# A change to a kernel

A Trainium2 kernel in raw Bass. Each change is traced through the code before it is run; then its result is given, and at the end why.

## The inputs

From the reference program:

~~~python
kernel_name = 'mk_seq_preln_d1_jaxref_r4_84cfb2'
~~~

The reference program's inputs, by name, type and shape:

~~~text
L0_attn_x: float32 [16, 512, 256]
L0_attn_qkv_w: float32 [256, 768]
L0_attn_qkv_b: float32 [768]
L0_attn_proj_w: float32 [256, 256]
L0_attn_proj_b: float32 [256]
L0_attn_norm1_g: float32 [256]
L0_attn_norm1_b: float32 [256]
L0_attn_norm2_g: float32 [256]
L0_attn_norm2_b: float32 [256]
L0_attn_fc1_w: float32 [256, 1024]
L0_attn_fc1_b: float32 [1024]
L0_attn_fc2_w: float32 [1024, 256]
L0_attn_fc2_b: float32 [256]
L0_ffn_alpha: float32 []
L0_ffn_w_gate: float32 [256, 8]
L0_ffn_b_gate: float32 [8]
L0_ffn_W1m: float32 [256, 1024]
L0_ffn_b1m: float32 [1024]
L0_ffn_W2m: float32 [1024, 256]
L0_ffn_b2m: float32 [256]
L0_ffn_W1e: float32 [8, 256, 1024]
L0_ffn_b1e: float32 [8, 1024]
L0_ffn_W2e: float32 [8, 1024, 256]
L0_ffn_b2e: float32 [8, 256]
~~~

## The kernel

This version passes the check below. Parts that the changes do not touch are left out, as marked.

~~~python
from contextlib import ExitStack
import concourse.bass as bass
# ... lines 3 to 9 stand in the diff
    def op(self, engine, kind, index, make, waits=(), dma=False, apart=False):
        if kind is not None:
            self.per[kind] = self.per.get(kind, 0) + (16 if dma else 1)
            assert (kind, index) not in self.count, (kind, index)
            self.count[(kind, index)] = self.per[kind]
        self.ops.append((self.stage, engine, kind, make, list(waits), 16 if dma else 1, apart))
    def emit(self, name, engine, sems, row_of, last=False):
        for stage, eng, kind, make, waits, amount, apart in self.ops:
            if eng != name or stage not in row_of:
                continue
            row = row_of[stage]
# ... lines 21 to 28 left out
            for k, at in least.items():
                engine.wait_ge(sems[k], row * self.per[k] + at)
# ... lines 31 to 33 left out
            if kind is not None:
                made.then_inc(sems[kind], amount)
# ... lines 36 to 38 left out
def before(kind, index):
    return ((kind, index), Back(1))
def beside(kind, index):
    return ((kind, index), Back(-1))
def build(nc, x, qkv_w, qkv_b, proj_w, proj_b, g1, b1, g2, b2, fc1_w, fc1_b, fc2_w, fc2_b,
          alpha, w_gate, b_gate, W1m, b1m, W2m, b2m, W1e, b1e, W2e, b2e, out):
    f32, f32r, u32 = mybir.dt.float32, mybir.dt.float32r, mybir.dt.uint32
    ALU, ACT, AX = mybir.AluOpType, mybir.ActivationFunctionType, mybir.AxisListType
    ROWS, T, D = x.shape
    HID = fc1_w.shape[1]
    E = w_gate.shape[1]
    KD, KH, NT = D // P, HID // P, T // P
    HD, RAD = 16, 7
    HS = 4
    QB = P // HS
    NB = T // QB
    KW = 48
    G = 2
    UB = NB // 2
    NP_ = UB // 2
    LEFT = 8
    ZW = LEFT + T + 26
    NCH = 3 * KH
    NX = 2 * KH
    RING = 4
    with ExitStack() as ctx:
        def sb(name, shape, dt=f32):
            return ctx.enter_context(nc.sbuf_tensor(name, shape, dt))
        def pair(name, shape):
            return [sb(f"{name}_hi", shape, f32r), sb(f"{name}_lo", shape, f32r)]
        wqkv = pair("wqkv", [P, KD, 3 * D])
# ... lines 70 to 74 left out
        CW = KD * P + D
        raw = sb("raw", [P, RING, CW])
        wx = pair("wx", [P, RING, CW])
        xin = sb("xin", [P, NT, D])
        y = sb("y", [P, NT, D])
        sx = sb("sx", [P, NT, D])
        acc = sb("acc", [P, NT, D])
        tm = sb("tm", [P, NT, D])
        zT = pair("zT", [P, KD, ZW])
        z3 = pair("z3", [P, KD, T])
        zf = sb("zf", [P, T])
        kT = sb("kT", [P, ZW])
        qm = sb("qm", [P, 2, UB, HS * QB])
        kb = sb("kb", [P, 2, UB, G * KW])
        vb = sb("vb", [P, NB // 2, KD * G, P])
# ... lines 90 to 118 stand in the diff
        idx = sb("idx", [1, 8], u32)
        idf = sb("idf", [1, 2])
        tw = sb("tw", [1, 4])
        al = sb("al", [1, 2])
# ... lines 123 to 129 stand in the diff
        psA = ctx.enter_context(nc.psum_tensor("psA", [P, 4, 512], f32))
        oE, oM = 0, E * KH
        oF = oM + KH
        oQK = oF + KH
# ... lines 134 to 137 left out
        def three(eng, dst, a, b, start, stop):
            for n, (u, v) in enumerate(((0, 0), (0, 1), (1, 0))):
                last = eng.matmul(dst, a[u], b[v], start=start and n == 0, stop=stop and n == 2)
            return last
        freed = {b: None for b in range(4)}
        def use(bank, readers):
            freed[bank] = readers
        def bankwait(bank):
            return [(("bank", bank), Back(1))] if freed[bank] is None else list(freed[bank])
        def ffn_weights(n):
# ... lines 148 to 154 left out
                return sp.dma_start(raw[:, s, KD * P:], W2e[bass.ds(ex, 1), m * P:(m + 1) * P, :].rearrange("a p n -> p (a n)"))
            free = [("w_hi", n - RING), ("w_lo", n - RING)] if n >= RING else [before("w_hi", NX - RING + n), before("w_lo", NX - RING + n)]
            op("sp", f"raw{s}", (n, 0), load1, free, dma=True)
            op("sp", f"raw{s}", (n, 1), load2, dma=True)
# ... lines 159 to 178 stand in the diff
            waits = [("z3_lo", 1)] if m == 0 else []
            if m >= KH:
                waits += [("w_lo", m - KH)]
            waits += [("gelu", m - 2)] if m >= 2 else [before("gelu", NCH - 2 + m)]
            def mm(pe, r, m=m):
                for k in range(KD):
                    last = three(pe, psB[:, m % 2, :], w1[k], [z[:, k, :] for z in z3], k == 0, k == KD - 1)
                return last
# ... lines 187 to 210 stand in the diff
            f, j = divmod(m, KH)
            waits = [("h_lo", m)]
            if j == 0:
                waits += [("acc", (f - 1, 1))] if f else [before("acc", (2, 1))]
            def mm(pe, r, j=j, m=m):
                for i in range(NT):
                    a = [h[:, q % 2, i * P:(i + 1) * P] for h in hr]
                    last = three(pe, psB[:, 2 + i // 2, (i % 2) * D:(i % 2 + 1) * D], a, w2,
                                 j == 0 and i % 2 == 0, j == KH - 1 and i % 2 == 1)
                return last
            op("pe", "down", m, mm, waits)
            if j == KH - 1:
                for h in range(2):
                    waits = [("down", m)] + ([("acc", (f - 1, h))] if f else [("acc0", 0)])
                    c = bc[:, 3 * E + f:3 * E + f + 1]
                    sl = acc[:, 2 * h:2 * h + 2, :].rearrange("p i n -> p (i n)")
                    op("dve", "acc", (f, h), lambda v, r, h=h, c=c, sl=sl: v.scalar_tensor_tensor(
                        sl, psB[:, 2 + h, :], c, sl, ALU.mult, ALU.add), waits)
        regs = {}
        def route_load():
            def load(sp, row):
                for e in range(2):
                    regs[e] = sp.value_load(idx[0:1, e:e + 1], min_val=0, max_val=E - 1)
            op("sp", None, None, lambda sp, row: load(sp, row), [("idx", 0)], apart=True)
# ... lines 235 to 244 stand in the diff
            for k in range(2):
                op("dve", "b1t", k, lambda v, r, k=k: v.tensor_tensor(
                    b1t[:, :, :], smallT[:, oE:oE + E * KH].rearrange("p (e c) -> p c e", e=E),
                    bc[:, k * E:(k + 1) * E].unsqueeze(1).to_broadcast([P, KH, E]), ALU.mult),
                   [("bc", 0)] + ([("b1x", 0)] if k else []))
                op("dve", "b1x", k, lambda v, r, k=k: v.tensor_reduce(b1x[:, k, :], b1t[:, :, :], AX.X, ALU.add),
# ... lines 251 to 257 stand in the diff
               [("route2", 0), before("store", 0), ("x2", 1)])
            use(b, [before("acc0", 0)])
        def stats(n, src, ready):
            for i in range(NT):
# ... lines 262 to 297 stand in the diff
        def transposes(kind, c, bank, waits):
            def mm(pe, r):
                for i in range(NT):
                    last = pe.transpose(psA[:, bank, i * P:(i + 1) * P], tm[:, i, c * P:(c + 1) * P], ident[:, :])
                return last
            op("pe", kind, c, mm, waits + bankwait(bank))
# ... lines 304 to 312 left out
        def split_plain(kind, c, bank, src_key, dst, off, free, accum=None):
# ... lines 314 to 319 left out
            use(bank, [(kind + "_lo", c)])
        def tr1(c):
            transposes("tr1", c, 2 + c, [("z", (0, NT - 1))])
# ... lines 323 to 361 stand in the diff
                for j in range(2):
                    base = LEFT - RAD + (4 * n + j) * QB
                    for k in range(KD):
                        last = three(pe, psA[:, bank, j * D:(j + 1) * D], [z[:, k, base:base + P] for z in zT],
                                     [w[:, k, 2 * D:] for w in wqkv], k == 0, k == KD - 1)
                return last
            op("pe", "val", n, mm, [("t1_lo", 1)] + bankwait(bank))
            for j in range(2):
                i = 2 * n + j
                kc = 0 if i == 0 else 2 if i == NB // 2 - 1 else 1
                for s in range(2):
                    rows = slice(64 * s, 64 * s + 64)
# ... lines 374 to 381 left out
        def score(u, b0):
            th = u % 2
            for h in range(2):
                bank = b0 + h
                def mm(pe, r, h=h, bank=bank):
                    for j in range(4):
                        b = 4 * h + j
                        dst = psA[:, bank, 0:4 * G * KW].rearrange("p (g b k) -> p g b k", g=G, k=KW)[:, :, place(j), :]
                        last = pe.matmul(dst, qm[:, th, b, :], kb[:, th, b, :].rearrange("p (g k) -> p g k", g=G),
                                         start=True, stop=True)
                    return last
                op("pe", "score", (u, h), mm, [("qm", (u, HS - 1)), ("kb", (u, 1))] + bankwait(bank))
# ... lines 394 to 401 left out
        def shift(u):
            th, s = u % 2, unit_scores(u)
            op("dve", "smax", u, lambda v, r: v.tensor_reduce(smax[:, th, :], s, AX.X, ALU.max), [("masked", (u, 1))])
            op("dve", "shift", u, lambda v, r: v.tensor_tensor(
                s, s, smax[:, th, :].unsqueeze(2).to_broadcast([P, UB * G, KW]), ALU.subtract), [("smax", u)])
        def exp(u):
            s = unit_scores(u)
# ... lines 409 to 417 stand in the diff
                bank = b0 + g
                def mm(pe, r, g=g, bank=bank):
                    for j in range(NP_):
                        last = pe.transpose(psA[:, bank, j * P:(j + 1) * P], pr[:, th, j // 2, g, 2 * (j % 2):2 * (j % 2) + 2, :].rearrange("p b k -> p (b k)"), ident[:, :])
                    return last
                op("pe", "trp", (u, g), mm, [("exp", u)] + bankwait(bank))
# ... lines 424 to 427 left out
        def attend(u, b0):
            c, th = divmod(u, 2)
            for g in range(G):
                bank = b0 + g
                def mm(pe, r, g=g, bank=bank):
                    for j in range(NP_):
                        last = pe.matmul(psA[:, bank, j * P:(j + 1) * P], pT[:, g, j, :],
                                         vb[:, th * NP_ + j, c * G + g, :], start=True, stop=True)
                    return last
                op("pe", "av", (u, g), mm, [("pT", (u, g)), ("vb", (NB // 2 - 1, 1))] + bankwait(bank))
# ... lines 438 to 453 left out
        def project(b0):
            for h in range(2):
                bank = b0 + h
                def mm(pe, r, h=h, bank=bank):
                    for j in range(2):
                        i = 2 * h + j
                        for k in range(KD):
                            last = three(pe, psA[:, bank, j * D:(j + 1) * D],
                                         [z[:, k, LEFT + i * P:LEFT + (i + 1) * P] for z in zT],
                                         [w[:, k, :] for w in wproj], k == 0, k == KD - 1)
                    return last
                op("pe", "proj", h, mm, [("tA_lo", 1)] + bankwait(bank))
                sl = y[:, 2 * h:2 * h + 2, :].rearrange("p i n -> p (i n)")
                op("dve", "x1", h, lambda v, r, bank=bank, sl=sl: v.tensor_tensor(sl, sl, psA[:, bank, :], ALU.add),
                   [("proj", h), ("yb", 0)])
# ... lines 469 to 475 stand in the diff
                sx[:, :, :], sx[:, :, :], bfc2[:, :].unsqueeze(1).to_broadcast([P, NT, D]), ALU.add), [("sx", 0)])
# ... lines 477 to 484 stand in the diff
                    zT, LEFT, [("proj", 1)], ("t2_lo", 0) if c else ("t1_lo", 1))
        def mlp_up(m):
            def mm(pe, r):
                for k in range(KD):
                    last = three(pe, psA[:, m % 2, :], [w[:, k, m * P:(m + 1) * P] for w in wf1],
                                 [z[:, k, LEFT:LEFT + T] for z in zT], k == 0, k == KD - 1)
                return last
# ... lines 492 to 499 stand in the diff
                for i in range(NT):
                    a = [h[:, q % 2, i * P:(i + 1) * P] for h in hr]
                    last = three(pe, psA[:, 2 + i // 2, (i % 2) * D:(i % 2 + 1) * D], a, [w[:, m, :] for w in wf2],
                                 m == 0 and i % 2 == 0, m == KH - 1 and i % 2 == 1)
                return last
            op("pe", "mdown", m, mm, [("mh_lo", m)] + (bankwait(2) + bankwait(3) if m == 0 else []))
            if m == KH - 1:
                for h in range(2):
                    sl = sx[:, 2 * h:2 * h + 2, :].rearrange("p i n -> p (i n)")
                    op("dve", "x2", h, lambda v, r, h=h, sl=sl: v.tensor_tensor(sl, sl, psA[:, 2 + h, :], ALU.add),
                       [("mdown", KH - 1), ("sxb", 0)])
# ... lines 511 to 522 stand in the diff
        def router(bank):
            def mm(pe, r):
                for k in range(KD):
                    last = pe.matmul(psA[0:1, bank, 0:E], msum[:, k:k + 1], wg[:, k, :], start=k == 0, stop=k == KD - 1)
                return last
            op("pe", "router", 0, mm, [("z3_hi", 1)] + bankwait(bank))
# ... lines 529 to 580 left out
        def weights(a, b):
            def f():
                for n in range(a, b):
                    s = n % RING
                    _, dst, _ = pieces[n]
                    op("sp", f"praw{s}", n, lambda sp, r, n=n: sp.dma_start(raw_piece(n), pieces[n][0]),
                       [("p_lo", n - RING)] if n >= RING else [], dma=True)
                    op("act", "p_hi", n, lambda a, r, n=n, dst=dst: a.activation(dst[0], raw_piece(n), ACT.Copy), [(f"praw{s}", n)])
                    op("dve", "p_lo", n, lambda v, r, n=n, dst=dst: v.tensor_tensor(
                        dst[1], raw_piece(n), dst[0].bitcast(f32), ALU.subtract), [("p_hi", n)])
            start_steps.append(f)
            return f
        def ready(n):
            def f():
                op("pe", None, None, lambda pe, r: None, [("p_lo", n - 1)])
            start_steps.append(f)
            return f
# ... lines 598 to 625 stand in the diff
        route_steps = (route_load, route_bcast, route_bias)
        def run_steps(s):
            for f in steps.get(s, ()):
                p.stage = "route" if f in route_steps else "start" if f in start_steps else "attn"
# ... lines 630 to 632 left out
        for q in range(len(order) + 2):
            if q < len(order):
                kind, m = order[q]
                if kind == "f":
                    p.stage = "ffn"
                    while loads < NX and loads < m + RING + 1:
                        ffn_weights(loads)
# ... lines 640 to 647 stand in the diff
                    mlp_up(m)
            if q >= 2:
# ... lines 650 to 655 stand in the diff
                (ffn_hidden if kind == "f" else mlp_hidden)(m, q)
            if q == 26:
                p.stage = "attn"
                op("sp", "xload", 0, lambda sp, r: sp.dma_start(
# ... lines 660 to 676 left out
                    engine.sem_inc(sems[k], p.per[k])
        def runs(engine, name):
            p.emit(name, engine, sems, {"start": 0, "attn": 0})
            with engine.Fori(0, ROWS - 1) as i:
                p.emit(name, engine, sems, {"route": i, "ffn": i, "attn": i + 1})
            p.emit(name, engine, sems, {"route": ROWS - 1, "ffn": ROWS - 1}, last=True)
        block = ctx.enter_context(nc.Block())
        @block.sync
        def _(sp):
            prime(sp, "sp")
            sp.dma_start(xin[:, :, :], x[0, :, :].rearrange("(i p) n -> p i n", p=P)).then_inc(start["x"], 16)
            rows = [(b1e.rearrange("e (c p) -> (e c) p", p=P), oE, E * KH), (b1m.rearrange("(c p) -> c p", p=P), oM, KH),
                    (fc1_b.rearrange("(c p) -> c p", p=P), oF, KH), (qkv_b.rearrange("(c p) -> c p", p=P)[0:2 * KD, :], oQK, 2 * KD),
                    (g1.rearrange("(c p) -> c p", p=P), oG1, KD), (b1.rearrange("(c p) -> c p", p=P), oB1, KD),
# ... lines 691 to 704 stand in the diff
        @block.gpsimd
        def _(g):
            prime(g, "pool")
            n = 0
            def link(ins):
                nonlocal n
                n += 1
                ins.then_inc(start["pool"], 1)
                g.wait_ge(start["pool"], n)
# ... lines 714 to 720 stand in the diff
                v = band[QB * h:QB * h + QB, :]
                link(g.affine_select(out=v, in_=v, compare_op=ALU.is_ge, fill=-1e30, base=0, pattern=[[1, KW]], channel_multiplier=-1))
                link(g.affine_select(out=v, in_=v, compare_op=ALU.is_ge, fill=-1e30, base=2 * RAD, pattern=[[-1, KW]], channel_multiplier=1))
            link(g.memset(hmask[:, :], 1.0))
            for h in range(2):
                v = hmask[64 * h:64 * h + 64, :]
                link(g.affine_select(out=v, in_=v, compare_op=ALU.is_ge, fill=0.0, base=0, pattern=[[-HD, HS]], channel_multiplier=1))
                link(g.affine_select(out=v, in_=v, compare_op=ALU.is_ge, fill=0.0, base=HD - 1, pattern=[[HD, HS]], channel_multiplier=-1))
# ... lines 729 to 735 stand in the diff
            assert n == N_POOL, n
        @block.vector
        def _(v):
# ... lines 739 to 744 left out
            v.wait_ge(start["rows"], 16 * 8)
            v.tensor_scalar(rrow[:, 3 * E:3 * E + 1], al[:, 0:1], 0.1, 1.0, ALU.max, ALU.min).then_inc(start["dve"], 1)
            v.wait_ge(start["dve"], len(zeros) + 1)
            v.tensor_scalar(al[:, 1:2], rrow[:, 3 * E:3 * E + 1], -1.0, 1.0, ALU.mult, ALU.add).then_inc(start["dve"], 1)
            v.wait_ge(start["dve"], len(zeros) + 2)
            v.wait_ge(start["smallP"], 1)
            v.tensor_copy(smallT[:, :], psA[:, 0, 0:NSM]).then_inc(start["smallT"], 1)
            v.wait_ge(start["smallT"], 1)
            v.wait_ge(start["x"], 16)
            v.wait_ge(start["pool"], N_POOL)
            runs(v, "dve")
        @block.scalar
        def _(a):
            prime(a, "act")
            a.wait_ge(start["smallT"], 1)
            a.wait_ge(start["dve"], len(zT) * 2 + 5)
            runs(a, "act")
        @block.tensor
        def _(pe):
            prime(pe, "pe")
            pe.wait_ge(start["small"], 16 * 8)
            pe.wait_ge(start["pool"], N_POOL)
            pe.transpose(psA[:, 0, 0:NSM], small[:, :], ident[0:NSM, 0:NSM]).then_inc(start["smallP"], 1)
            pe.wait_ge(start["smallT"], 1)
            pe.wait_ge(start["rows"], 16 * 8)
# ... lines 770 to 791 left out
~~~

## The check

Each version is built for the chip and then run in the instruction-level simulator with its race detector on. The run must end, and the outputs must be finite and agree with the reference within bounds. A version can fail by a data race, a semaphore race, a deadlock, NaN or inf, wrong values, a read of memory that it has not written, or a refusal by the build. The simulator fills memory that was never written with NaN and refuses most reads of bytes that still belong to an earlier tile. The race detector takes semaphore waits and drains, with what follows from them, as order. Queue order serves between TensorE's matmuls and transposes, except in the row-tile case below; on another engine it does not order a compute instruction's write after an earlier compute instruction's read, whatever the distance. It also counts as data races, when nothing orders them, two engines on one PSUM bank and 32-partition quadrant, reads included; two matmuls from different row tiles of one tiling mode into one bank and quadrant; and two Pool instructions in which different Q7 cores both read or both write the same 16 partitions, the cores being counted from each operand's start partition. A wait on an engine's compute instruction covers its earlier compute instructions. Most reads of SBUF or PSUM bytes last written under another tensor's name are refused, padding included.

## Change 1, to the kernel above

~~~diff
--- before.py
+++ after.py
@@ -3,7 +3,7 @@
 from concourse import mybir
 P = 128
 EPS = 1e-5
-N_POOL = 23
+N_POOL = 22
 class Plan:
     def __init__(self):
         self.ops, self.count, self.per, self.stage, self.final = [], {}, {}, None, {}
@@ -90,29 +90,30 @@
         pr = sb("pr", [P, 2, 2, G, 4, 64])
         pT = sb("pT", [P, G, NP_, P])
         smax = sb("smax", [P, 2, UB * G])
-        ssum = sb("ssum", [P, 2, UB * G])
         rinv = sb("rinv", [P, 4, 2, G, 4])
-        hf = sb("hf", [P, 2, T])
+        hf = sb("hf", [P, 3, T])
         hr = pair("hr", [P, 2, T])
         ident = sb("ident", [P, P])
         band = sb("band", [P, KW])
         hmask = sb("hmask", [P, HS])
-        ones = sb("ones", [1, P])
+        one = sb("one", [1, 1])
+        ones = one[:, :].to_broadcast([1, P])
         keep = sb("keep", [P, 3])
         bv = sb("bv", [P, D])
         bproj = sb("bproj", [P, D])
         bfc2 = sb("bfc2", [P, D])
         b2all = sb("b2all", [E + 1, D])
         NSM = E * KH + 2 * KH + 2 * KD + 4 * KD
-        small = sb("small", [NSM, P])
+        small = pT[0:NSM, 0, 0, :]
         smallT = sb("smallT", [P, NSM])
         wg = sb("wg", [P, KD, E])
         bg = sb("bg", [1, E])
         iota = sb("iota", [1, E])
-        mhalf = sb("mhalf", [P, NT])
+        mhalf = sb("mhalf", [P, 2 * NT])
         st = sb("st", [P, NT, 6])
         mv = sb("mv", [P, 3, NT, 2])
-        rs = sb("rs", [P, 6, NT])
+        ve = sb("ve", [P, 2 * NT])
+        rs = sb("rs", [P, 4 * NT])
         msum = sb("msum", [P, KD])
         lg = sb("lg", [1, E])
         m8 = sb("m8", [1, 8])
@@ -123,7 +124,7 @@
         NR = 3 * E + 3
         rrow = sb("rrow", [1, NR])
         bc = sb("bc", [P, NR])
-        cb = sb("cb", [E + 1, P])
+        cb = sb("cb", [E + 1, 1])
         b1x = sb("b1x", [P, 2, KH])
         b1t = sb("b1t", [P, KH, E])
         psB = ctx.enter_context(nc.psum_tensor("psB", [P, 4, 512], f32))
@@ -159,20 +160,20 @@
         def ffn_split(n):
             s = n % RING
             free = ("down", KH + n - RING) if n >= RING else before("down", NCH - RING + n)
-            op("act", "w_hi", n, lambda a, r, s=s: a.activation(wx[0][:, s, :], raw[:, s, :], ACT.Copy),
-               [(f"raw{s}", (n, 1)), free])
-            op("dve", "w_lo", n, lambda v, r, s=s: v.tensor_tensor(wx[1][:, s, :], raw[:, s, :], wx[0][:, s, :].bitcast(f32), ALU.subtract),
+            op("pool", "w_hi", n, lambda g, r, s=s: g.tensor_scalar(wx[0][:, s, :], raw[:, s, :], 1.0, 0.0, ALU.mult, ALU.add),
+               [(f"raw{s}", (n, 1)), free], apart=True)
+            op("pool", "w_lo", n, lambda g, r, s=s: g.tensor_tensor(wx[1][:, s, :], raw[:, s, :], wx[0][:, s, :].bitcast(f32), ALU.subtract),
                [("w_hi", n)])
         def chunk_weights(m):
             if m < KH:
                 return ([[w[:, k, m * P:(m + 1) * P] for w in wm1] for k in range(KD)], [w[:, m, :] for w in wm2])
             s = (m - KH) % RING
             return ([[w[:, s, k * P:(k + 1) * P] for w in wx] for k in range(KD)], [w[:, s, KD * P:] for w in wx])
-        def h_split(kinds, m, pos, up_key, src, func, bias, h_free, t_free):
-            op("act", kinds[0], m, lambda a, r: a.activation(hf[:, pos, :], src, func, bias=bias), [up_key] + t_free)
-            op("act", kinds[1], m, lambda a, r: a.activation(hr[0][:, pos, :], hf[:, pos, :], ACT.Copy),
+        def h_split(kinds, m, pos, fpos, up_key, src, func, bias, h_free, t_free):
+            op("act", kinds[0], m, lambda a, r: a.activation(hf[:, fpos, :], src, func, bias=bias), [up_key] + t_free)
+            op("act", kinds[1], m, lambda a, r: a.activation(hr[0][:, pos, :], hf[:, fpos, :], ACT.Copy),
                [(kinds[0], m)] + h_free)
-            op("dve", kinds[2], m, lambda v, r: v.tensor_tensor(hr[1][:, pos, :], hf[:, pos, :], hr[0][:, pos, :].bitcast(f32), ALU.subtract),
+            op("dve", kinds[2], m, lambda v, r: v.tensor_tensor(hr[1][:, pos, :], hf[:, fpos, :], hr[0][:, pos, :].bitcast(f32), ALU.subtract),
                [(kinds[1], m)])
         def ffn_up(m):
             w1, _ = chunk_weights(m)
@@ -187,24 +188,24 @@
             op("pe", "up", m, mm, waits)
         SPLIT = 19
         order = [("f", m) for m in range(SPLIT)] + [("m", m) for m in range(KH)] + [("f", m) for m in range(SPLIT, NCH)]
-        def ring_free(q):
-            me = order[q][0]
-            prev, m = order[q - 2]
-            if me == "f" and prev == "f":
-                return ([("down", m)], [("h_lo", m)]) if q >= 2 else ([before("down", m)], [before("h_lo", m)])
-            if me == "m" and prev == "m":
-                return [("mdown", m)], [("mh_lo", m)]
+        def ring_free(q, depth, ffn_kind, mlp_kind):
+            me, m = order[q]
+            prev, n = order[q - depth]
             if me == "m":
-                return [before("down", m)], [before("h_lo", m)]
-            own = order[q - 2 - KH][1]
-            return [beside("mdown", m), ("down", own)], [beside("mh_lo", m), ("h_lo", own)]
+                return [(mlp_kind, n)] if prev == "m" else [before(ffn_kind, n)]
+            own = [(ffn_kind, m - depth)] if m >= depth else []
+            if q < depth:
+                return [before(ffn_kind, NCH - depth + q)]
+            return [beside(mlp_kind, n)] + own if prev == "m" else [(ffn_kind, n)]
+        def hidden_free(q):
+            return ring_free(q, 2, "down", "mdown"), ring_free(q, 3, "h_lo", "mh_lo")
         def ffn_hidden(m, q):
             if m < KH:
                 bias = smallT[:, oM + m:oM + m + 1]
             else:
                 bias = b1x[:, (m - KH) // KH, m % KH:m % KH + 1]
-            h_free, t_free = ring_free(q)
-            h_split(("gelu", "h_hi", "h_lo"), m, q % 2, ("up", m), psB[:, m % 2, :], ACT.Gelu_apprx_tanh, bias,
+            h_free, t_free = hidden_free(q)
+            h_split(("gelu", "h_hi", "h_lo"), m, q % 2, q % 3, ("up", m), psB[:, m % 2, :], ACT.Gelu_apprx_tanh, bias,
                     h_free, t_free + ([("b1x", 1)] if m == KH else []))
         def ffn_down(m, q):
             _, w2 = chunk_weights(m)
@@ -235,10 +236,10 @@
         def route_bcast():
             b = 0
             def mm(pe, r):
-                pe.matmul(psA[:, b, 0:NR], ones[:, :], rrow[:, :], start=True, stop=True)
-                return pe.matmul(psA[0:E + 1, b, 256:256 + P], rrow[:, 2 * E:3 * E + 1], ones[:, :], start=True, stop=True)
+                pe.matmul(psA[:, b, 0:NR], ones, rrow[:, :], start=True, stop=True)
+                return pe.matmul(psA[0:E + 1, b, 256:257], rrow[:, 2 * E:3 * E + 1], one[:, :], start=True, stop=True)
             op("pe", "route1", 0, mm, [("rrow", 6), ("bank", b)])
-            op("dve", "cb", 0, lambda v, r: v.tensor_copy(cb[:, :], psA[0:E + 1, b, 256:256 + P]),
+            op("dve", "cb", 0, lambda v, r: v.tensor_copy(cb[:, :], psA[0:E + 1, b, 256:257]),
                [("route1", 0), before("route2", 0)])
             op("dve", "bc", 0, lambda v, r: v.tensor_copy(bc[:, :], psA[:, b, 0:NR]), [before("acc", (2, 1)), before("b1x", 1)])
             use(b, [before("bc", 0)])
@@ -251,7 +252,7 @@
                    [("b1t", k), before("gelu", NCH - 1)])
         def route_bias():
             b = 1
-            op("pe", "route2", 0, lambda pe, r: pe.matmul(psA[:, b, 0:D], cb[:, :], b2all[:, :], start=True, stop=True),
+            op("pe", "route2", 0, lambda pe, r: pe.matmul(psA[:, b, 0:D], cb[:, :].to_broadcast([E + 1, P]), b2all[:, :], start=True, stop=True),
                [("cb", 0), ("bank", b)])
             op("dve", "acc0", 0, lambda v, r: v.tensor_tensor(
                 acc[:, :, :], sx[:, :, :], psA[:, b, 0:D].unsqueeze(1).to_broadcast([P, NT, D]), ALU.add),
@@ -262,36 +263,30 @@
                 op("dve", "st", (n, i), lambda v, r, i=i: v.bn_stats(st[:, i, :], src[:, i, :]),
                    (ready[i] if i < len(ready) else []) + ([("mv", (n - 1, i))] if n else [before("mv", (2, i))]))
                 op("dve", "mv", (n, i), lambda v, r, i=i, n=n: v.bn_aggr(mv[:, n, i, :], st[:, i, :]),
-                   [("st", (n, i))] + ([before("rp", (6, 8, 10)[n])] if i == 0 else []), apart=True)
-        rp = [0]
-        def pool_small(dst, a, b_, o, extra=()):
-            n = rp[0]
-            rp[0] += 1
-            op("pool", "rp", n, lambda g, r: g.tensor_tensor(dst, a, b_, o),
-               ([("rp", n - 1)] if n else []) + list(extra))
-        def rstd(n, last_reader):
-            var = mv[:, n, :, 1]
-            pool_small(rs[:, 2 * n, :], var, epst[:, :], ALU.add, [("mv", (n, NT - 1))] + last_reader)
-            pool_small(rs[:, 2 * n + 1, :], rs[:, 2 * n, :], mhalf[:, :], ALU.pow)
-        epst = sb("epst", [P, NT])
-        rn = sb("rn", [P, 3, NT])
+                   [("st", (n, i))] + ([before("rstd", n)] if i == 0 else []), apart=True)
+        def power(n, adds, free):
+            w = len(adds) * NT
+            at = (0, 2 * NT, 3 * NT)[n]
+            for j, (a_, b_) in enumerate(adds):
+                op("pool", "vare", (n, j), lambda g, r, j=j, a_=a_, b_=b_: g.tensor_scalar(
+                    ve[:, j * NT:(j + 1) * NT], mv[:, n, :, 1], a_, b_, ALU.mult, ALU.add),
+                   [("mv", (n, NT - 1)), ("rstd", n - 1) if n else before("rstd", 2)], apart=True)
+            op("pool", "rstd", n, lambda g, r: g.tensor_tensor(rs[:, at:at + w], ve[:, 0:w], mhalf[:, 0:w], ALU.pow),
+               [("vare", (n, len(adds) - 1))] + free)
+            return rs[:, at:at + w]
         def norm1_stats():
             stats(0, xin, [[before("xload", 0)]])
-            rstd(0, [before("y", NT - 1)])
-            r0, v0 = rs[:, 1, :], mv[:, 0, :, 1]
-            pool_small(rn[:, 0, :], v0, r0, ALU.mult)
-            pool_small(rn[:, 0, :], rn[:, 0, :], r0, ALU.mult)
-            pool_small(rn[:, 0, :], rn[:, 0, :], epst[:, :], ALU.add)
-            pool_small(rn[:, 1, :], rn[:, 0, :], mhalf[:, :], ALU.pow)
-            pool_small(rn[:, 2, :], rn[:, 1, :], r0, ALU.mult)
-        def norm1_apply():
+        def norm1_power():
+            power(0, [(1.0, EPS), (1.0 + EPS, EPS * EPS)], [before("y", NT - 1), before("z", (0, NT - 1))])
+        def norm1_z():
             for i in range(NT):
                 op("dve", "z", (0, i), lambda v, r, i=i: v.tensor_scalar(
-                    tm[:, i, :], xin[:, i, :], mv[:, 0, i, 0:1], rn[:, 2, i:i + 1], ALU.subtract, ALU.mult),
-                   [("rp", 6), before("tr3", 1)] if i == 0 else [])
+                    tm[:, i, :], xin[:, i, :], mv[:, 0, i, 0:1], rs[:, NT + i:NT + i + 1], ALU.subtract, ALU.mult),
+                   [("rstd", 0), before("tr3", 1)] if i == 0 else [])
+        def norm1_y():
             for i in range(NT):
                 op("dve", "y", i, lambda v, r, i=i: v.tensor_scalar(
-                    y[:, i, :], xin[:, i, :], mv[:, 0, i, 0:1], rs[:, 1, i:i + 1], ALU.subtract, ALU.mult),
+                    y[:, i, :], xin[:, i, :], mv[:, 0, i, 0:1], rs[:, i:i + 1], ALU.subtract, ALU.mult),
                    [before("sx", 0)] if i == 0 else [])
             op("pool", "yb", 0, lambda g, r: g.tensor_tensor(
                 y[:, :, :], y[:, :, :], bproj[:, :].unsqueeze(1).to_broadcast([P, NT, D]), ALU.add), [("y", NT - 1)])
@@ -323,39 +318,41 @@
             zf_free = ("t1_lo", 0) if c else before("t2_lo", 1)
             split_T("t1", c, 2 + c, ("tr1", c), smallT[:, oG1 + c:oG1 + c + 1], smallT[:, oB1 + c:oB1 + c + 1],
                     zT, LEFT, [before("mup", KH - 1)], zf_free)
-        def qk(c):
-            for which, bank in ((1, 0), (0, 1)):
-                col = which * D + c * P
-                def mm(pe, r, bank=bank, col=col):
-                    for k in range(KD):
-                        last = three(pe, psA[:, bank, :], [w[:, k, col:col + P] for w in wqkv],
-                                     [z[:, k, LEFT:LEFT + T] for z in zT], k == 0, k == KD - 1)
-                    return last
-                op("pe", "qk", (c, which), mm, [("t1_lo", 1)] + bankwait(bank))
-                j = which * KD + c
-                bias = smallT[:, oQK + j:oQK + j + 1]
-                if which == 1:
-                    op("act", "kT", c, lambda a, r, bank=bank, bias=bias: a.activation(
-                        kT[:, LEFT:LEFT + T], psA[:, bank, :], ACT.Identity, bias=bias),
-                       [("qk", (c, 1)), ("kb", (1, 1)) if c else before("kb", (3, 1))])
-                    use(bank, [("kT", c)])
+        def project_qk(c, which, bank):
+            col = which * D + c * P
+            def mm(pe, r):
+                for k in range(KD):
+                    last = three(pe, psA[:, bank, :], [w[:, k, col:col + P] for w in wqkv],
+                                 [z[:, k, LEFT:LEFT + T] for z in zT], k == 0, k == KD - 1)
+                return last
+            op("pe", "qk", (c, which), mm, [("t1_lo", 1)] + bankwait(bank))
+        def keys(c):
+            project_qk(c, 1, 0)
+            j = KD + c
+            op("act", "kT", c, lambda a, r: a.activation(
+                kT[:, LEFT:LEFT + T], psA[:, 0, :], ACT.Identity, bias=smallT[:, oQK + j:oQK + j + 1]),
+               [("qk", (c, 1)), ("kb", (1, 1)) if c else before("kb", (3, 1))])
+            use(0, [("kT", c)])
             for th in range(2):
                 u = 2 * c + th
                 for g in range(G):
                     rows = slice(64 * g, 64 * g + 64)
-                    base = LEFT - RAD + th * UB * QB
-                    win = bass.AP(kT[rows, base:base + 1].tensor, kT[rows, base:base + 1].offset,
-                                  [kT[rows, base:base + 1].ap[0], [QB, UB], [1, KW]])
+                    first = kT[rows, LEFT - RAD + th * UB * QB:LEFT - RAD + th * UB * QB + 1]
+                    win = bass.AP(first.tensor, first.offset, [first.ap[0], [QB, UB], [1, KW]])
                     op("act", "kb", (u, g), lambda a, r, th=th, g=g, rows=rows, win=win: a.activation(
                         kb[rows, th, :, g * KW:(g + 1) * KW], win, ACT.Copy),
                        [("kT", c), ("score", (u - 2, 1)) if c else before("score", (u + 2, 1))])
-                for s in range(HS):
-                    op("dve", "qm", (u, s), lambda v, r, th=th, s=s, c=c: v.tensor_scalar(
-                        qm[:, th, :, s * QB:(s + 1) * QB],
-                        psA[:, 1, th * UB * QB:(th + 1) * UB * QB].rearrange("p (b q) -> p b q", q=QB),
-                        smallT[:, oQK + c:oQK + c + 1], hmask[:, s:s + 1], ALU.add, ALU.mult),
-                       [("qk", (c, 0)), ("score", (u - 2, 1)) if c else before("score", (u + 2, 1))])
-            use(1, [("qm", (2 * c + 1, HS - 1))])
+        def queries(c):
+            project_qk(c, 0, 1)
+        def query_blocks(u):
+            c, th = divmod(u, 2)
+            for s in range(HS):
+                op("dve", "qm", (u, s), lambda v, r, s=s: v.tensor_scalar(
+                    qm[:, th, :, s * QB:(s + 1) * QB],
+                    psA[:, 1, th * UB * QB:(th + 1) * UB * QB].rearrange("p (b q) -> p b q", q=QB),
+                    smallT[:, oQK + c:oQK + c + 1], hmask[:, s:s + 1], ALU.add, ALU.mult),
+                   [("qk", (c, 0)), ("score", (u - 2, 1)) if c else before("score", (u + 2, 1))])
+            use(1, [("qm", (u, HS - 1))])
         def values(n):
             bank = 2 + n % 2
             def mm(pe, r):
@@ -409,9 +406,9 @@
             op("act", "exp", u, lambda a, r: a.activation(s, s, ACT.Exp), [("shift", u)])
         def sums(u):
             th, s = u % 2, unit_scores(u)
-            op("dve", "ssum", u, lambda v, r: v.tensor_reduce(ssum[:, th, :], s, AX.X, ALU.add), [("exp", u)])
+            op("dve", "ssum", u, lambda v, r: v.tensor_reduce(smax[:, th, :], s, AX.X, ALU.add), [("exp", u)])
             op("dve", "rinv", u, lambda v, r: v.reciprocal(
-                rinv[:, u, :, :, :].rearrange("p t g b -> p (t g b)"), ssum[:, th, :]), [("ssum", u)])
+                rinv[:, u, :, :, :].rearrange("p t g b -> p (t g b)"), smax[:, th, :]), [("ssum", u)])
         def probT(u, b0):
             th = u % 2
             for g in range(G):
@@ -469,7 +466,8 @@
                 use(bank, [("x1", h)])
         def norm2_stats():
             stats(1, y, [[("x1", 0)], [], [("x1", 1)], []])
-            rstd(1, [before("z", (1, NT - 1))])
+            power(1, [(1.0, EPS)], [before("z", (1, NT - 1))])
+        def shortcut():
             op("pool", "sx", 0, lambda g, r: g.tensor_tensor(sx[:, :, :], xin[:, :, :], y[:, :, :], ALU.add),
                [("x1", 1), before("acc0", 0)])
             op("pool", "sxb", 0, lambda g, r: g.tensor_tensor(
@@ -477,8 +475,8 @@
         def norm2_apply():
             for i in range(NT):
                 op("dve", "z", (1, i), lambda v, r, i=i: v.tensor_scalar(
-                    tm[:, i, :], y[:, i, :], mv[:, 1, i, 0:1], rs[:, 3, i:i + 1], ALU.subtract, ALU.mult),
-                   [("rp", 8), ("trA", 1)] if i == 0 else [])
+                    tm[:, i, :], y[:, i, :], mv[:, 1, i, 0:1], rs[:, 2 * NT + i:2 * NT + i + 1], ALU.subtract, ALU.mult),
+                   [("rstd", 1), ("trA", 1)] if i == 0 else [])
         def tr2(c, bank):
             transposes("tr2", c, bank, [("z", (1, NT - 1))])
             split_T("t2", c, bank, ("tr2", c), smallT[:, oG2 + c:oG2 + c + 1], smallT[:, oB2 + c:oB2 + c + 1],
@@ -492,8 +490,8 @@
             op("pe", "mup", m, mm, [("t2_lo", 1)] + bankwait(m % 2))
             use(m % 2, [("mgelu", m)])
         def mlp_hidden(m, q):
-            h_free, t_free = ring_free(q)
-            h_split(("mgelu", "mh_hi", "mh_lo"), m, q % 2, ("mup", m), psA[:, m % 2, :], ACT.Gelu,
+            h_free, t_free = hidden_free(q)
+            h_split(("mgelu", "mh_hi", "mh_lo"), m, q % 2, q % 3, ("mup", m), psA[:, m % 2, :], ACT.Gelu,
                     smallT[:, oF + m:oF + m + 1], h_free, t_free)
         def mlp_down(m, q):
             def mm(pe, r):
@@ -511,12 +509,12 @@
                     use(2 + h, [("x2", h)])
         def norm3_stats():
             stats(2, sx, [[("x2", 0)], [], [("x2", 1)], []])
-            rstd(2, [before("z", (2, NT - 1))])
+            power(2, [(1.0, EPS)], [before("z", (2, NT - 1))])
         def norm3_apply():
             for i in range(NT):
                 op("dve", "z", (2, i), lambda v, r, i=i: v.tensor_scalar(
-                    tm[:, i, :], sx[:, i, :], mv[:, 2, i, 0:1], rs[:, 5, i:i + 1], ALU.subtract, ALU.mult),
-                   [("rp", 10), ("tr2", 1)] if i == 0 else [])
+                    tm[:, i, :], sx[:, i, :], mv[:, 2, i, 0:1], rs[:, 3 * NT + i:3 * NT + i + 1], ALU.subtract, ALU.mult),
+                   [("rstd", 2), ("tr2", 1)] if i == 0 else [])
         def tr3(c, bank):
             transposes("tr3", c, bank, [("z", (2, NT - 1))])
             split_plain("z3", c, bank, ("tr3", c), z3, 0, [before("up", NCH - 1), before("router", 0)], msum[:, c:c + 1])
@@ -598,28 +596,30 @@
         def both(f, *args):
             return lambda: [f(*a) for a in args]
         steps = {
-            -1: [route_load, weights(0, 4), norm1_stats],
-            1: [route_bcast],
-            2: [norm1_apply, route_bias],
-            3: [both(tr1, (0,), (1,)), weights(4, 6)],
-            4: [ready(4), both(qk, (0,))],
-            5: [both(values, (0,), (1,)), weights(6, 8)],
-            6: [both(score, (0, 0)), both(values, (2,)), both(shift, (0,))],
-            7: [both(score, (1, 0)), both(values, (3,)), both(shift, (1,)), weights(8, 10)],
-            8: [both(exp, (0,), (1,)), both(qk, (1,)), both(sums, (0,))],
-            9: [both(probT, (0, 0)), both(sums, (1,))],
-            10: [both(attend, (0, 2)), both(probT, (1, 0)), both(score, (2, 0)), both(shift, (2,)), weights(10, 12)],
-            11: [both(attend, (1, 2)), both(score, (3, 0)), both(shift, (3,)), both(exp, (2,), (3,)), both(sums, (2,))],
-            12: [both(probT, (2, 0)), both(sums, (3,)), weights(12, 13)],
-            13: [both(attend, (2, 2)), both(probT, (3, 0))],
-            14: [both(attend, (3, 2))],
-            15: [both(attT, (0, 0), (1, 1)), ready(5), both(project, (2,)), norm2_stats],
+            -1: [route_load, weights(0, 4), norm1_stats, norm1_power],
+            1: [route_bcast, norm1_z],
+            2: [route_bias, both(tr1, (0,), (1,))],
+            3: [norm1_y, weights(4, 6)],
+            4: [ready(4), both(keys, (0,)), both(queries, (0,)), both(query_blocks, (0,))],
+            5: [both(query_blocks, (1,)), both(values, (0,)), weights(6, 8)],
+            6: [both(score, (0, 0)), both(shift, (0,)), both(values, (1,))],
+            7: [both(score, (1, 0)), both(shift, (1,)), both(exp, (0,), (1,)), both(values, (2,)), weights(8, 10)],
+            8: [both(keys, (1,)), both(queries, (1,)), both(query_blocks, (2,)), both(sums, (0,))],
+            9: [both(values, (3,)), both(query_blocks, (3,)), both(probT, (0, 0)), both(sums, (1,))],
+            10: [both(attend, (0, 2)), both(probT, (1, 0)), weights(10, 12)],
+            11: [both(score, (2, 0)), both(shift, (2,)), both(attend, (1, 2))],
+            12: [both(score, (3, 0)), both(shift, (3,)), both(exp, (2,), (3,)), both(sums, (2,)), weights(12, 13)],
+            13: [both(probT, (2, 0)), both(sums, (3,))],
+            14: [both(attend, (2, 2)), both(probT, (3, 0)), both(attend, (3, 2))],
+            15: [both(attT, (0, 0), (1, 1)), ready(5)],
+            16: [both(project, (2,)), norm2_stats],
             17: [norm2_apply],
             18: [both(tr2, (0, 0), (1, 1)), ready(13)],
+            20: [shortcut],
             22: [weights(13, 17)],
             24: [weights(17, 21)],
-            28: [norm3_stats],
-            30: [norm3_apply],
+            SPLIT + 9: [norm3_stats],
+            SPLIT + 11: [norm3_apply],
             31: [both(tr3, (0, 0), (1, 1))],
             32: [both(router, (2,))],
         }
@@ -640,8 +640,6 @@
                         loads += 1
                     if 3 <= m < 3 + RING:
                         ffn_split(m - 3)
-                    if RING <= m - KH + 1 < NX:
-                        ffn_split(m - KH + 1)
                     ffn_up(m)
                 else:
                     p.stage = "attn"
@@ -650,6 +648,8 @@
                 kind, m = order[q - 2]
                 p.stage = "ffn" if kind == "f" else "attn"
                 (ffn_down if kind == "f" else mlp_down)(m, q - 2)
+                if kind == "f" and KH <= m < NCH - RING:
+                    ffn_split(m - KH + RING)
             if q < len(order):
                 kind, m = order[q]
                 p.stage = "ffn" if kind == "f" else "attn"
@@ -691,14 +691,14 @@
                     (g2.rearrange("(c p) -> c p", p=P), oG2, KD), (b2.rearrange("(c p) -> c p", p=P), oB2, KD)]
             for src, at, n in rows:
                 sp.dma_start(small[at:at + n, :], src).then_inc(start["small"], 16)
-            one = lambda a: a.rearrange("(o n) -> o n", o=1)
+            row = lambda a: a.rearrange("(o n) -> o n", o=1)
             for src, dst in ((qkv_b[2 * D:3 * D], bv), (proj_b, bproj), (fc2_b, bfc2)):
-                sp.dma_start(dst[:, :], one(src).to_broadcast([P, D])).then_inc(start["rows"], 16)
+                sp.dma_start(dst[:, :], row(src).to_broadcast([P, D])).then_inc(start["rows"], 16)
             sp.dma_start(b2all[0:E, :], b2e).then_inc(start["rows"], 16)
-            sp.dma_start(b2all[E:E + 1, :], one(b2m)).then_inc(start["rows"], 16)
+            sp.dma_start(b2all[E:E + 1, :], row(b2m)).then_inc(start["rows"], 16)
             sp.dma_start(wg[:, :, :], w_gate.rearrange("(k p) e -> p k e", p=P)).then_inc(start["rows"], 16)
-            sp.dma_start(bg[:, :], one(b_gate)).then_inc(start["rows"], 16)
-            sp.dma_start(al[:, 0:1], one(alpha)).then_inc(start["rows"], 16)
+            sp.dma_start(bg[:, :], row(b_gate)).then_inc(start["rows"], 16)
+            sp.dma_start(al[:, 0:1], row(alpha)).then_inc(start["rows"], 16)
             sp.wait_ge(start["smallT"], 1)
             runs(sp, "sp")
             sp.wait_ge(sems["store"], (ROWS + 1) * p.per["store"])
@@ -714,7 +714,6 @@
             link(g.memset(ident[:, :], 0.0))
             link(g.affine_select(out=ident[:, :], in_=ident[:, :], compare_op=ALU.not_equal, fill=1.0, base=0,
                                  pattern=[[-1, P]], channel_multiplier=1))
-            link(g.memset(epst[:, :], EPS))
             link(g.memset(mhalf[:, :], -0.5))
             link(g.memset(band[:, :], 0.0))
             for h in range(HS):
@@ -729,7 +728,7 @@
             link(g.memset(keep[:, :], 1.0))
             link(g.affine_select(out=keep[:, 0:1], in_=keep[:, 0:1], compare_op=ALU.is_ge, fill=0.0, base=-RAD, pattern=[[0, 1]], channel_multiplier=1))
             link(g.affine_select(out=keep[:, 2:3], in_=keep[:, 2:3], compare_op=ALU.is_ge, fill=0.0, base=64 + QB + RAD - 1, pattern=[[0, 1]], channel_multiplier=-1))
-            link(g.memset(ones[:, :], 1.0))
+            link(g.memset(one[:, :], 1.0))
             link(g.iota(iota[:, :], pattern=[[1, E]], base=0, channel_multiplier=0, allow_small_or_imprecise_dtypes=True))
             g.wait_ge(start["rows"], 16 * 8)
             runs(g, "pool")
~~~

### Trace

1. The hunks, in order.
- `N_POOL` goes from 23 to 22.
- Buffers: `ssum` is gone. `hf` has 3 slots. `ones` is a broadcast of `one` [1,1]. `small` is a view of `pT`. `mhalf`, `rs` and `cb` are resized, `ve` is new, and `epst` and `rn` are gone.
- `ffn_split` moves to Pool, and `h_split` gains `fpos`.
- `ring_free` is rewritten with a depth.
- `route1` and `route2` use broadcast operands.
- `rp` becomes `vare`/`rstd`. norm1 is split into power, z and y.
- `qk` becomes `keys`, `queries` and `query_blocks`.
- Sums go into `smax`. The `sx` ops move into `shortcut`.
- The step table is re-timed, and later splits follow `ffn_down`.
- `one` is renamed `row` in the sync block, and the start memsets change.

2. Shapes. Each 512-column bank holds two D-wide blocks, so D=256, KD=2, T=512 and NT=4. The old steps 28 and 30 equal `SPLIT + 9` and `SPLIT + 11`, consistent with KH=8, NCH=24, NX=16 and 32 entries in `order`. Taking E=8 gives NSM=92.

3. Start block. One `link` leaves (`epst`) and the `ones` memset becomes `one`, so 23-1=22 agrees with `N_POOL`. `mhalf` is filled over all 8 columns. PE and DVE wait on `start["pool"]` before their runs. The local `one` lambda, which would have hidden the tensor, is renamed at every use.

4. Does `small` in `pT` collide? The DMAs write rows of `pT[0:92,0,0,:]` and PE transposes them after 16*8. DVE waits `smallP`, then copies and increments `smallT`; ACT waits `smallT`. Any `pT` writer on either engine follows that read, and the bytes keep the name `pT`. Closed.

5. Space, per partition. The five weight pairs whose declarations are left out are taken from their uses.
- Weights 12288+4096+4*16384=81920; `raw` and `wx` 24576; the five row buffers 20480.
- `zT` 8736, `z3` 8192, `zf` 2048, `kT` 2184, `qm` 8192, `kb` 6144, `vb` 16384, `pr` 8192, `pT` 4096, `hf` 6144, `hr` 8192.
- `ident`, `band`, biases, `b2all` and `smallT` 5168; small tensors about 1412.
- Total about 212060, against 208 KiB = 212992 (the Trainium skill's SBUF page gives about 208 KiB usable). Rounding to 32 bytes adds under 300. Growth is about 344 bytes. It fits, narrowly.

6. Route. `ones` has shape [1,128] with step 0, giving K=1, M=128. The second matmul writes 9 partitions by 1 column at 256, and `cb` copies [9,1]. `route2` broadcasts `cb` to [9,128], so every partition gets the same sum as before. `cb` still waits `before("route2",0)`. Both matmuls into bank 0 have K=1 at partition 0, one row tile.

7. Norm arithmetic. Before, the factor was (v/(v+e)+e)^-0.5 times (v+e)^-0.5, which is (v+ev+e²)^-0.5. The new second add is v*(1+EPS)+EPS². They are equal. `rs[:,0:4]` serves y, 4:8 serves z0, 8:12 z1 and 12:16 z2; the readers use those offsets.

8. Is `ve` rewritten under a reader? `vare` of n waits `rstd` n-1, or last row's `rstd` 2. `rstd` waits the last `vare`. `rs` for n=0 waits last row's `y` 3 and `z` (0,3). `mv` (n,0) waits `before("rstd",n)`, which follows the `vare` reads. `y` has no `rstd` wait, but `norm1_z` precedes it on DVE and has waited `rstd` 0. Closed.

9. `ffn_split` on Pool touches only SBUF. `w_lo` waits `w_hi`. The split index is m-KH+4 for m=8..19, so n=4..15, all covered once, with 0..3 at q=3..6. The free wait for n=4 is `("down",8)`. Pool's `w_hi` n overwrites `wx[0]` that Pool's `w_lo` n-4 read: `raw{s}` n is issued after SP waited `w_lo` n-4. Closed.

10. Could it deadlock? Load 8 stands at q=4 on SP and waits split 4, placed at q=10. Split 4 needs `down` 8, which needs load 0. Load 15 waits split 11 (`down` 15, q=17). Split 15 follows `down` 19 at q=29, before `up` 23 at q=31. Pool's other ops (`yb`, `sx`, `rstd`) depend on earlier places. No cycle in the printed ops.

11. Ring, depth 2. q=0 waits last `down` 22 (q=30, even) and q=1 `down` 23. q=19 waits `before("down",17)`. q=27 waits beside `mdown` 6 and `down` 17. The slots match.

12. Ring, depth 3. q=0 uses slot 0 and waits last `h_lo` 21, but entry 21 sat at q=29, slot 2; slot 0's last user was q=30, `h_lo` 22. q=1 waits `h_lo` 22 while slot 1 belonged to q=31, `h_lo` 23. Is this a race? `gelu` waits `("up", m)`, and PE reaches `up` 0 only after `down` 23 of the previous row, which waited `h_lo` 23. Matmuls complete in program order, and a wait on one covers its predecessors. The same relation holds everywhere, since `down` of q-3 precedes `up` of q. The mis-numbered wait is harmless.

13. After the prologue, row 0's `gelu` 0 must follow the MLP reads. `up` 0 waits `z3_lo` 1, which follows `x2` and `mdown` 7. Closed.

14. Sums in `smax`. `ssum` u waits `exp` u, which waited `shift` u, the old reader. `rinv` u reads; then `smax` u+2 writes on the same queue. It waits `("masked",(u+2,1))`. That op reads PSUM scores; its line is left out, and its being on DVE is likely rather than shown. In any case u+2 is scored after `trp`/`sums` of u: step 8 against 11, step 9 against 12. If on DVE, that wait covers `rinv`.

15. Bank 1. `queries(0)` fills it at step 4; `query_blocks` 0 and 1 follow at 4 and 5. The next PE user is `score(0,0)` at 6, waiting `qm` (1,3). `queries(1)` at 8 and block 3 at 9 precede `probT(0,0)`. `kb` (2,g) waits `score` (0,1), issued at 6. Values are in banks 2,3 and end at 9 before `attend` at 10. `probT(3)` follows `attend(2)` at 14.

16. `shortcut` at 20 waits `x1` 1 and last `acc0`; `x2` waits `sxb` at q=28. `xload` is issued at 26, after it; its wait list is left out. `y` waits `before("sx",0)`, and DVE has by then waited far later events.

17. Weighing. No printed line yields a fault. The riskiest new access is the three-slot `hf` overwrite with its off-by-one wait, closed by the `up` wait together with `down`'s `h_lo` wait. Remaining doubt lies in the narrow space and the omitted `masked`, `xload` and priming lines. The forecast is that it passes.

Verdict before the run: it passes the check (chance of passing: 84 in 100).

### Result

The version passed the check.

## Why change 1 passed

A near version was refused by the build:

~~~text
AssertionError: ran out of SBUF while allocating tensor m8 (dt.float32[1, 8]); need 32B, have 0B (base=229344, top=229344)
  line 787, in kernel: build(nc, *args)
  line 119, in build: m8 = sb("m8", [1, 8])
  line 66, in sb: return ctx.enter_context(nc.sbuf_tensor(name, shape, dt))
~~~

From that version to this one (the hunks that bear on the fault; 7 others are left out):

~~~diff
--- before.py
+++ after.py
@@ -91,5 +91,4 @@
         pT = sb("pT", [P, G, NP_, P])
         smax = sb("smax", [P, 2, UB * G])
-        ssum = sb("ssum", [P, 2, UB * G])
         rinv = sb("rinv", [P, 4, 2, G, 4])
         hf = sb("hf", [P, 3, T])
@@ -98,5 +97,6 @@
         band = sb("band", [P, KW])
         hmask = sb("hmask", [P, HS])
-        ones = sb("ones", [1, P])
+        one = sb("one", [1, 1])
+        ones = one[:, :].to_broadcast([1, P])
         keep = sb("keep", [P, 3])
         bv = sb("bv", [P, D])
@@ -105,5 +105,5 @@
         b2all = sb("b2all", [E + 1, D])
         NSM = E * KH + 2 * KH + 2 * KD + 4 * KD
-        small = sb("small", [NSM, P])
+        small = pT[0:NSM, 0, 0, :]
         smallT = sb("smallT", [P, NSM])
         wg = sb("wg", [P, KD, E])
@@ -125,5 +125,5 @@
         rrow = sb("rrow", [1, NR])
         bc = sb("bc", [P, NR])
-        cb = sb("cb", [E + 1, P])
+        cb = sb("cb", [E + 1, 1])
         b1x = sb("b1x", [P, 2, KH])
         b1t = sb("b1t", [P, KH, E])
@@ -237,8 +237,8 @@
             b = 0
             def mm(pe, r):
-                pe.matmul(psA[:, b, 0:NR], ones[:, :], rrow[:, :], start=True, stop=True)
-                return pe.matmul(psA[0:E + 1, b, 256:256 + P], rrow[:, 2 * E:3 * E + 1], ones[:, :], start=True, stop=True)
+                pe.matmul(psA[:, b, 0:NR], ones, rrow[:, :], start=True, stop=True)
+                return pe.matmul(psA[0:E + 1, b, 256:257], rrow[:, 2 * E:3 * E + 1], one[:, :], start=True, stop=True)
             op("pe", "route1", 0, mm, [("rrow", 6), ("bank", b)])
-            op("dve", "cb", 0, lambda v, r: v.tensor_copy(cb[:, :], psA[0:E + 1, b, 256:256 + P]),
+            op("dve", "cb", 0, lambda v, r: v.tensor_copy(cb[:, :], psA[0:E + 1, b, 256:257]),
                [("route1", 0), before("route2", 0)])
             op("dve", "bc", 0, lambda v, r: v.tensor_copy(bc[:, :], psA[:, b, 0:NR]), [before("acc", (2, 1)), before("b1x", 1)])
@@ -253,5 +253,5 @@
         def route_bias():
             b = 1
-            op("pe", "route2", 0, lambda pe, r: pe.matmul(psA[:, b, 0:D], cb[:, :], b2all[:, :], start=True, stop=True),
+            op("pe", "route2", 0, lambda pe, r: pe.matmul(psA[:, b, 0:D], cb[:, :].to_broadcast([E + 1, P]), b2all[:, :], start=True, stop=True),
                [("cb", 0), ("bank", b)])
             op("dve", "acc0", 0, lambda v, r: v.tensor_tensor(
@@ -407,7 +407,7 @@
         def sums(u):
             th, s = u % 2, unit_scores(u)
-            op("dve", "ssum", u, lambda v, r: v.tensor_reduce(ssum[:, th, :], s, AX.X, ALU.add), [("exp", u)])
+            op("dve", "ssum", u, lambda v, r: v.tensor_reduce(smax[:, th, :], s, AX.X, ALU.add), [("exp", u)])
             op("dve", "rinv", u, lambda v, r: v.reciprocal(
-                rinv[:, u, :, :, :].rearrange("p t g b -> p (t g b)"), ssum[:, th, :]), [("ssum", u)])
+                rinv[:, u, :, :, :].rearrange("p t g b -> p (t g b)"), smax[:, th, :]), [("ssum", u)])
         def probT(u, b0):
             th = u % 2
@@ -691,12 +692,12 @@
             for src, at, n in rows:
                 sp.dma_start(small[at:at + n, :], src).then_inc(start["small"], 16)
-            one = lambda a: a.rearrange("(o n) -> o n", o=1)
+            row = lambda a: a.rearrange("(o n) -> o n", o=1)
             for src, dst in ((qkv_b[2 * D:3 * D], bv), (proj_b, bproj), (fc2_b, bfc2)):
-                sp.dma_start(dst[:, :], one(src).to_broadcast([P, D])).then_inc(start["rows"], 16)
+                sp.dma_start(dst[:, :], row(src).to_broadcast([P, D])).then_inc(start["rows"], 16)
             sp.dma_start(b2all[0:E, :], b2e).then_inc(start["rows"], 16)
-            sp.dma_start(b2all[E:E + 1, :], one(b2m)).then_inc(start["rows"], 16)
+            sp.dma_start(b2all[E:E + 1, :], row(b2m)).then_inc(start["rows"], 16)
             sp.dma_start(wg[:, :, :], w_gate.rearrange("(k p) e -> p k e", p=P)).then_inc(start["rows"], 16)
-            sp.dma_start(bg[:, :], one(b_gate)).then_inc(start["rows"], 16)
-            sp.dma_start(al[:, 0:1], one(alpha)).then_inc(start["rows"], 16)
+            sp.dma_start(bg[:, :], row(b_gate)).then_inc(start["rows"], 16)
+            sp.dma_start(al[:, 0:1], row(alpha)).then_inc(start["rows"], 16)
             sp.wait_ge(start["smallT"], 1)
             runs(sp, "sp")
@@ -728,5 +729,5 @@
             link(g.affine_select(out=keep[:, 0:1], in_=keep[:, 0:1], compare_op=ALU.is_ge, fill=0.0, base=-RAD, pattern=[[0, 1]], channel_multiplier=1))
             link(g.affine_select(out=keep[:, 2:3], in_=keep[:, 2:3], compare_op=ALU.is_ge, fill=0.0, base=64 + QB + RAD - 1, pattern=[[0, 1]], channel_multiplier=-1))
-            link(g.memset(ones[:, :], 1.0))
+            link(g.memset(one[:, :], 1.0))
             link(g.iota(iota[:, :], pattern=[[1, E]], base=0, channel_multiplier=0, allow_small_or_imprecise_dtypes=True))
             g.wait_ge(start["rows"], 16 * 8)
~~~

The tightest place is SBUF space. The near version already had the three-slot `hf` and stopped at `m8`: "need 32B, have 0B (base=229344, top=229344)". The message sets the rule: a partition's allocations must end by 229344, 32 bytes below 224 KiB.

Ahead of `m8`, the lines that differ free 128 bytes (`ssum` folded into `smax`), 512 (`small` becomes a view of `pT`) and 480 (`ones` becomes the one-element `one`, counted as 32 bytes). That makes 1120. A `[1, P]` tensor costs its 512 bytes on every partition. From `m8` to `b1t` the version needs about 768 bytes, with `cb` cut from 512 to 32 and E=8 assumed. About 352 should remain; the exact remainder is not printed.

The reuse stays ordered. `ssum` waits `("exp", u)`, which follows `shift`, the old reader of `smax`. `small` is transposed before `smallT` releases the engines. `to_broadcast` feeds the matmuls the same values that the full tensors held.

The `hf` rotation also holds. `gelu` waits `("up", m)`. Within a row, TensorE issued the `down` of three entries earlier before that `up`, and that `down` had waited for its `h_lo`; from one row to the next, `up` 0 comes after `down` 22 and 23 of the previous row, which had waited for theirs. The Trainium skill says matmuls complete in program order.

On a chip. No chip run of this version is shown, and a pass in the simulator leaves that open.

The trace in hindsight. The forecast was right. Step 5 decided the space question and step 12 the `hf` overwrite. Step 5 is wrong in "small tensors about 1412": with E=8 they sum to 1540, so "about 212060" becomes 212188, or 212480 with 32-byte rounding. Its limit of 212992 is 32 bytes above what the message implies if the 16 KiB scratch lies below. By that count the near version should have stood 128 bytes lower at `m8` than the message says, so a small allocation or assumption is unaccounted for.

E=8 was assumed. Steps 14 and 16 rested partly on left-out lines (`masked`, the `xload` waits). The pass settles those and the priming for the simulator.

To carry over. When a change adds a buffer slot in a nearly full SBUF, add up every tensor per partition, counting one-row tensors at full row bytes, and then check the last reader of each buffer that is folded into another.
